# A change to a kernel

A Trainium2 kernel in raw Bass. Each change is traced through the code before it is run; then its result is given, and at the end why.

## The inputs

The reference program's inputs, by name, type and shape:

~~~text
x: float32 [8, 100, 512]
ctx_1024: float32 [8, 722, 512]
L0_xattn_w_q: float32 [512, 512]
L0_xattn_w_k: float32 [512, 512]
L0_xattn_w_v: float32 [512, 512]
L0_xattn_w_o: float32 [512, 512]
L0_ffn_gate_w: float32 [8, 512]
L0_ffn_balance_bias: float32 [8]
L0_ffn_w1: float32 [8, 1024, 512]
L0_ffn_w2: float32 [8, 512, 1024]
L1_xattn_Wq: float32 [512, 512]
L1_xattn_bq: float32 [512]
L1_xattn_Wk: float32 [512, 512]
L1_xattn_bk: float32 [512]
L1_xattn_Wv: float32 [512, 512]
L1_xattn_bv: float32 [512]
L1_xattn_Wo: float32 [512, 512]
L1_xattn_bo: float32 [512]
L1_ffn_Wg: float32 [8, 512]
L1_ffn_ln_scale: float32 [8, 512]
L1_ffn_ln_bias: float32 [8, 512]
L1_ffn_W1: float32 [8, 512, 128]
L1_ffn_b1: float32 [8, 128]
L1_ffn_W2: float32 [8, 128, 512]
L1_ffn_b2: float32 [8, 512]
~~~

## The kernel

This version passes the check below. Parts that the changes do not touch are left out, as marked.

~~~python
from contextlib import ExitStack
import concourse.bass as bass
import numpy as np
from concourse import mybir
NB, TQ, D = 8, 100, 512
NT = NB * TQ
NK = 722
NH, DH = 16, 32
NE = 8
HID0 = 1024
HID1 = 128
P = 128
C = D // P
# ... lines 14 to 18 left out
W_SCALE = 256.0
# ... lines 20 to 27 left out
STEPS = NH + 2
K_UNIT = {(u[1], u[2]): n for n, u in enumerate(UNITS) if u[0] == "K"}
PAIR_LAST = [K_UNIT[(1, 1)], K_UNIT[(3, 1)]]
def pass_steps():
    width = [D if u[0] == "V" else HALF_K for u in UNITS]
    total, done = 3 * C * sum(width), 0
    steps = [[] for _ in range(NH)]
    for u in range(NU):
        for c in range(C):
            for k in range(3):
                done += width[u]
                steps[(done * NH - 1) // total].append((u, c, k))
    return steps
PASSES_AT = pass_steps()
ENDS_AT = [[u for u, c, k in step if (c, k) == (C - 1, 2)] for step in PASSES_AT]
for pair in range(2):
    assert PAIR_LAST[pair] in sum(ENDS_AT[8 * pair + 7:], [])
assert max(map(len, ENDS_AT)) <= 2
def build(nc, a):
# ... lines 47 to 51 left out
    with ctx:
        def sb(name, shape, dt=fp32):
            return ctx.enter_context(nc.sbuf_tensor(name, shape, dt))
        def sem(name):
            return ctx.enter_context(nc.semaphore(name))
# ... lines 57 to 60 left out
        yT = xTf
# ... lines 62 to 81 left out
        red = sb("red", [P, NH // 2, DH])
        rowsum = sb("rowsum", [P, 2, NH])
        rrec = sb("rrec", [P, NH // 2])
# ... lines 85 to 96 left out
        Kst = part(NH * NK // 2, fp16).rearrange("p (h n) -> p h n", h=NH)
        V = [part(KT_TILES * NH * DH, fp16).rearrange("p (t h s d) -> p t h s d", t=KT_TILES, h=NH, s=2)
             for _ in range(2)]
        qst_at = at[0]
        Qst = [part(NH * TQ // 2, fp16).rearrange("p (h q) -> p h q", h=NH) for _ in range(2)]
        pr_at = at[0]
        Pr = [part(KT_TILES * P) for _ in range(2)]
        PT = [part(KT_TILES * P, fp16).rearrange("p (s t q) -> p s t q", s=2, t=KT_TILES) for _ in range(2)]
# ... lines 105 to 113 left out
        w1 = part(C * HID0, fp16).rearrange("p (s c n) -> p s c n", s=2, c=C)
# ... lines 115 to 131 left out
        wf1 = wf.rearrange("p (c n) -> p c n", c=C)
        wfe = wf.rearrange("p (c e n) -> p c e n", c=C, e=NE)
        w1e = w1[:, :, :, :].rearrange("p s c (e n) -> p s c e n", e=NE)
# ... lines 135 to 140 left out
        psum = ctx.enter_context(nc.psum_tensor("psum", [P, 8, 512], fp32))
        S_BANK, T_BANK, O_BANK, J_BANK = 0, 2, 4, 6
        hidden_bias = psum[:, O_BANK, NB * NE:NB * NE + NE]
        LOGITS_OUT = (15, 20)
        SPREAD_BANKS = (O_BANK + 1, J_BANK + 1)
        x_in, ident_in, small_in, bias_in = sem("x_in"), sem("ident_in"), sem("small_in"), sem("bias_in")
        bo_in, bo_add, const_set, bias_split = sem("bo_in"), sem("bo_add"), sem("const_set"), sem("bias_split")
        pad_set, id16_set, lns_scaled = sem("pad_set"), sem("id16_set"), sem("lns_scaled")
        w_in = [sem(f"w_in{k}") for k in range(4)]
        w_hi, w_split, w_scaled = sem("w_hi"), sem("w_split"), sem("w_scaled")
        ln_st, ln_ag, ln_var, ln_rs, ln_out = sem("ln_st"), sem("ln_ag"), sem("ln_var"), sem("ln_rs"), sem("ln_out")
        ts_ps, ts_hi, ts_lo = sem("ts_ps"), sem("ts_hi"), sem("ts_lo")
        ot_ps, ot_hi, ot_lo = sem("ot_ps"), sem("ot_hi"), sem("ot_lo")
        q_ps, q_hi, q_lo = sem("q_ps"), sem("q_hi"), sem("q_lo")
        qst_in = [sem(f"qst_in{k}") for k in range(2)]
        kst_in = [sem(f"kst_in{k}") for k in range(2)]
        ctx_in, ctx_begun, ctx_hi, ctx_split = sem("ctx_in"), sem("ctx_begun"), sem("ctx_hi"), sem("ctx_split")
        ctx0_hi = sem("ctx0_hi")
        proj_ps, proj_hi, proj_lo = sem("proj_ps"), sem("proj_hi"), sem("proj_lo")
        scores, maxed, probs = sem("scores"), sem("maxed"), sem("probs")
        probsT, pt_hi, pt_lo = sem("probsT"), sem("pt_hi"), sem("pt_lo")
        pv, norm_chain, attn_rows, attn_out = sem("pv"), sem("norm_chain"), sem("attn_rows"), sem("attn_out")
# ... lines 163 to 168 stand in the diff
        yt_ps, x_new = sem("yt_ps"), sem("x_new")
        b2_in, b2_hi, b2_split = sem("b2_in"), sem("b2_hi"), sem("b2_split")
        mask_ps, mask_out = sem("mask_ps"), sem("mask_out")
        bh_ps, bh_out, w1m_hi = sem("bh_ps"), sem("bh_out"), sem("w1m_hi")
        out_written = sem("out_written")
        OT_AT = {2 * k: k for k in range(NB - 1)}
        PROD_AT = {2 * k + 2 + i: (k, i) for k in range(NB - 1) for i in range(2)}
        ADD_AT = {2 * k + 4: k for k in range(NB - 1)}
        MOMENTS_AT = {2 * k + 5: k for k in range(NB - 1)}
        APPLY_AT = {2 * k + 6: k for k in range(6)}
        LNT_AT = {2 * k + 7: k for k in range(6)}
        def weight_chunks_at(s, layer, b):
            if b == NB - 2 and 4 <= s < 8:
                return [(layer, 3, s - 4)]
            if b == NB - 2 and layer == 0 and 8 <= s < 12:
                return [(1, 2, s - 8)]
            if b == NB - 1 and layer == 0 and 3 <= s < 11:
                return [(1, (s - 3) // C, (s - 3) % C)]
            return []
        def expert_chunks_at(s, layer, b):
# ... lines 189 to 194 stand in the diff
            return []
        W_ORDER = ((0, 1, 2, 3), (2, 0, 1, 3))
        def w_count(layer, k, c):
            return 16 * layer + 4 * W_ORDER[layer].index(k) + c + 1
        def head(gb, par, h):
            return (gb, par, h) if h >= 0 else (gb - 1, 1 - par, h + NH)
        block = ctx.enter_context(nc.Block())
        @block.sync
        def _(sp):
            def load_weights(layer, k):
                sp.dma_start(Wf[layer][k], a[("wk", "wv", "wq", "wo")[k] + str(layer)]).then_inc(w_in[k], 16)
            def apart():
                sp.wait_ge(x_in, 16)
            def load_ctx(b):
                sp.dma_start(ctxF[:, :, :], a["ctx"][bass.ds(b, 1), :, :, :].rearrange("o p c n -> p (o c) n"))\
                    .then_inc(ctx_in, 16)
            def stack_q(b, par):
                for r in range(3):
                    for j in range(4):
                        src = QT[32 * j:32 * j + 32, r // 2, :, bass.ds(b * TQ, TQ)]
                        sp.dma_start(Qst[par][32 * r:32 * r + 32, j:NH:4, :], src).then_inc(qst_in[par], 16)
# ... lines 216 to 240 left out
            for layer in range(2):
                g0 = layer * NB
                if layer == 1:
                    sp.wait_ge(fw_split, 2 * NE)
# ... lines 245 to 280 left out
                if layer == 0:
# ... lines 282 to 284 left out
                    sp.wait_ge(fw_split, 1)
                    sp.dma_start(wf, a["w2_0"][0]).then_inc(wf_in, 16)
                    with sp.Fori(1, NE) as e:
                        sp.wait_ge(fw_split, 2 * e)
# ... lines 289 to 291 left out
                        sp.wait_ge(fw_split, 2 * e + 1)
# ... lines 293 to 295 left out
                else:
                    sp.dma_start(b2f[0:NE, :], a["b2"]).then_inc(b2_in, 16)
                    sp.wait_ge(fw_split, 2 * NE + 1)
# ... lines 299 to 305 left out
        def _(pool):
            def split_ctx(gb, par):
# ... lines 308 to 311 left out
                nc.gpsimd.tensor_tensor(ctxH[par][:, 1, :, :], ctxF[:, :, :], ctxH[par][:, 0, :, :], ALU.subtract)\
                    .then_inc(ctx_split, 1)
            def norm_root(n, b):
                pool.wait_ge(ln_var, NB * n + b + 1)
                nc.gpsimd.tensor_tensor(rstd[0:TQ, b:b + 1], ve[0:TQ, b:b + 1], mhalf[0:TQ, :], ALU.pow)\
                    .then_inc(ln_rs, 1)
            def norm_roots(n):
                pool.wait_ge(ln_var, NB * n + NB)
                nc.gpsimd.tensor_tensor(rstd[0:TQ, :], ve[0:TQ, :], mhalf[0:TQ, :].broadcast_to([TQ, NB]), ALU.pow)\
                    .then_inc(ln_rs, NB)
            def rescale(weights):
                nc.gpsimd.tensor_scalar(weights, weights, W_SCALE, None, ALU.mult).then_inc(w_scaled, 1)
            def weight_scale(layer, k, c):
                pool.wait_ge(w_in[k], 16 * (layer + 1))
                rescale(Wf[layer][k][:, c, :])
            def w1_scale(k):
                pool.wait_ge(wf_in, 16)
                rescale(wf1[:, k, :])
            def weight_low(layer, k, c):
                pool.wait_ge(w_hi, w_count(layer, k, c))
                nc.gpsimd.tensor_tensor(W[:, k, 1, c, :], Wf[layer][k][:, c, :], W[:, k, 0, c, :], ALU.subtract)\
# ... lines 333 to 341 stand in the diff
                if layer == 1:
                    pool.wait_ge(h_ps, 2 * HT * NE)
                    split_ctx(g0, 0)
                norm_roots(2 * layer)
                split_ctx(g0 + 1, 1)
                with pool.Fori(0, 3) as i:
                    for par in range(2):
                        gb = g0 + 2 * i + par
                        pool.wait_ge(proj_ps, (gb + 1) * NU)
                        split_ctx(gb + 2, par)
                for s in range(STEPS):
# ... lines 353 to 366 stand in the diff
            def bank(k, rows, cols):
                return psum[0:rows, k, 0:cols]
            def rows_transpose(k, b, done):
                for c in range(C):
                    last = nc.tensor.transpose(psum[:, k, c * TQ:(c + 1) * TQ],
                                               tok[0:TQ, b, c * P:(c + 1) * P], ident[0:TQ, 0:TQ])
                last.then_inc(done, 1)
            def three(out, lhs, rhs, first=True, last=True, passes=range(3)):
                n = len(lhs)
                for c in range(n):
                    for k in passes:
                        l_, r_ = lhs[c][k == 2], rhs[c][k == 1]
                        ins = mm(out, l_, r_, start=first and c == 0 and k == 0,
                                 stop=last and c == n - 1 and k == 2)
                return ins
            def xT_of(c, cols):
                return tuple(xT[:, s, c, cols] for s in range(2))
            def queries(layer, us):
                for u in us:
# ... lines 386 to 399 left out
            def project(layer, gb, par, u, c, passes=range(3), static_first=False):
# ... lines 401 to 413 left out
                if UNITS[u][0] == "K":
# ... lines 415 to 422 left out
                    ins = three(
                        out, [(W[:, 0, 0, c, cols], W[:, 0, 1, c, cols])],
                        [tuple(ctxH[par][:, s, c, half * HALF_K:(half + 1) * HALF_K] for s in range(2))], **ends)
                else:
                    t = UNITS[u][1]
                    r = key_rows(t)
                    ins = three(
                        bank(k, r, D), [tuple(ctxH[par][:, s, c, t * P:t * P + r] for s in range(2))],
                        [(W[:, 1, 0, c, :], W[:, 1, 1, c, :])], **ends)
                if c == C - 1 and passes[-1] == 2:
                    ins.then_inc(proj_ps, 1)
            def score(gb, par, h, first):
                if h % 8 == 0:
                    pe.wait_ge(kst_in[h // 8], 192 * (gb + 1))
                if h > 0 or not first:
                    pe.wait_ge(probs, gb * NH + h)
# ... lines 439 to 442 left out
            def probs_transpose(gb, h, first):
                pe.wait_ge(probs, gb * NH + h + 1)
                for k in range(2):
                    if h > 0 or not first:
                        pe.wait_ge(pt_lo, 2 * (gb * NH + h) + k - 1)
# ... lines 448 to 452 left out
            def values(gb, par, h):
                if h == 0:
                    pe.wait_ge(proj_lo, (gb + 1) * NU)
                pe.wait_ge(pt_lo, 2 * (gb * NH + h + 1))
# ... lines 457 to 479 left out
            def output_product(layer, k, half):
                if k == 0 and half == 0:
                    pe.wait_ge(w_split, w_count(layer, 3, 3))
                if half == 0:
                    pe.wait_ge(ot_lo, NB * layer + k + 1)
                    if k > 0:
                        pe.wait_ge(o_add, NB * layer + k)
                cs = (2 * half, 2 * half + 1)
                ins = three(bank(J_BANK + 1, TQ, D), [xT_of(c, slice(k * TQ, (k + 1) * TQ)) for c in cs],
                            [(W[:, 3, 0, c, :], W[:, 3, 1, c, :]) for c in cs], first=half == 0, last=half == 1)
                if half == 1:
                    ins.then_inc(o_ps, 1)
# ... lines 492 to 500 left out
            def attend(layer, gb, par, first=False, more=True):
                pe.wait_ge(qst_in[par], (gb - par) * 96 + 192)
                for s in range(NH if more else STEPS):
                    if s < NH:
                        score(gb, par, s, first)
                    if (s > 0 or not first) and s <= NH:
# ... lines 507 to 509 left out
                    if more:
# ... lines 511 to 514 left out
                    if not more and s in OT_AT:
                        output_transpose(layer, OT_AT[s])
                    if not more and s in LNT_AT:
                        norm_transpose(layer, LNT_AT[s])
                    if not more and layer == 1 and 12 <= s < 16:
                        hidden_biases(2 * (s - 12))
                    if not more and s == 16:
                        for b in range(NB // 2):
                            gate(layer, b)
            def gate(layer, b):
                if b == 0:
                    pe.wait_ge(small_in, 16 * 8)
                    pe.wait_ge(attn_rows, 2 * NB * (layer + 1) - 1)
                if layer == 1 and b == NB // 2:
                    pe.wait_ge(bh_out, 1)
                    pe.wait_ge(g_chain, LOGITS_OUT[0])
                pe.wait_ge(ts_lo, NB * (2 * layer + 1) + b + 1)
                for c in range(C):
                    last = mm(psum[0:TQ, O_BANK, b * NE:(b + 1) * NE], xTf[:, c, b * TQ:(b + 1) * TQ],
                              gateT[:, layer, c, :], start=c == 0, stop=c == C - 1)
                if b == NB - 1 or layer == 1 and b == NB // 2 - 1:
                    last.then_inc(g_ps, 1)
            def hidden_biases(e0):
                if e0 == 0:
                    pe.wait_ge(wf_in, 16 * (2 * NE + 1))
                    pe.wait_ge(attn_rows, 4 * NB - 1)
                for e in (e0, e0 + 1):
                    for c in range(C):
                        last = mm(hidden_bias[:, e:e + 1], wf1[:, c, e * P:(e + 1) * P],
# ... lines 544 to 557 stand in the diff
                        b = 4 * half + k
                        for s in range(splits):
                            last = mm(psum[:, SPREAD_BANKS[n % 2], k * TQ:(k + 1) * TQ],
                                      g_h[0:TQ, s, b, e:e + 1].broadcast_to([TQ, P]), ident16[0:TQ, 0:TQ],
                                      start=s == 0, stop=s == splits - 1)
                    last.then_inc(comb_ps, 1)
            def mask_rows():
                pe.wait_ge(bh_out, 1)
                pe.wait_ge(ts_lo, 4 * NB)
                for half in range(2):
                    for k in range(4):
                        last = mm(psum[0:NE, O_BANK + 2 * half, k * TQ:(k + 1) * TQ], g_c[0:TQ, 4 * half + k, :],
                                  ident[0:TQ, 0:TQ], start=True, stop=True)
                    last.then_inc(mask_ps, 1)
            def expert(xe, first, layer, between):
                pe.wait_ge(fw_split, 2 * xe + 1)
                for n in range(2 * HT):
                    half, j = n // HT, n % HT
                    if not (first and n < 4):
                        pe.wait_ge(h_act, xe * 2 * HT + n - 3)
                    if first and n == HT:
                        pe.wait_ge(ts_lo, NB * (2 * layer + 2))
                    cols = slice(j * P, (j + 1) * P)
                    three(bank(n % 4, P, HALF_T), [(w1[:, 0, c, cols], w1[:, 1, c, cols]) for c in range(C)],
                          [xT_of(c, slice(half * HALF_T, (half + 1) * HALF_T)) for c in range(C)]).then_inc(h_ps, 1)
                    for job in between.get(("h", n), []):
                        job()
                pe.wait_ge(fw_split, 2 * xe + 2)
                for u in range(2 * C):
                    half, m = u // C, u % C
                    if not (first and u < 4):
                        pe.wait_ge(y_mul, xe * 2 * C + u - 3)
                    out = bank(4 + u % 4, P, HALF_T)
                    cols = slice(half * HALF_T, (half + 1) * HALF_T)
                    if layer == 1:
                        for s in range(2):
                            mm(out, b2h[0:NE, s, m * P:(m + 1) * P], maskT[0:NE, cols], start=s == 0, stop=False)
                    for j in range(HT):
                        if m == 0:
                            pe.wait_ge(h_lo, xe * 2 * HT + half * HT + j + 1)
                        ins = three(out, [(w2[:, 0, j, m * P:(m + 1) * P], w2[:, 1, j, m * P:(m + 1) * P])],
                                    [tuple(hc[:, s, j, cols] for s in range(2))],
                                    first=j == 0 and layer == 0, last=j == HT - 1)
                    ins.then_inc(y_ps, 1)
                    for job in between.get(("y", u), []):
                        job()
            def y_rows(layer, b):
                if layer == 0:
                    pe.wait_ge(y_add, 2 + 2 * C * NE)
# ... lines 607 to 610 left out
                for c in range(C):
                    last = nc.tensor.transpose(psum[0:TQ, T_BANK + b % 2, c * P:(c + 1) * P],
                                               yT[:, c, b * TQ:(b + 1) * TQ], ident[:, :])
                last.then_inc(yt_ps, 1)
            pe.wait_ge(const_set, 1)
            for layer in range(2):
# ... lines 617 to 637 left out
                pe.wait_ge(pad_set, layer + 1)
                attend(layer, g0, 0, first=True)
                with pe.Fori(0, 2) as i:
                    attend(layer, g0 + 2 * i + 1, 1)
                    attend(layer, g0 + 2 * i + 2, 0)
                attend(layer, g0 + NB - 3, 1)
                attend(layer, g0 + NB - 2, 0)
                attend(layer, g0 + NB - 1, 1, more=False)
                def last_rows():
                    output_transpose(layer, NB - 1)
                def last_product():
                    norm_transpose(layer, NB - 2)
                    output_product(layer, NB - 1, 0)
                    output_product(layer, NB - 1, 1)
                    for b in range(4, NB - 1):
                        gate(layer, b)
                def last_norm():
                    norm_transpose(layer, NB - 1)
                def last_gate():
# ... lines 657 to 664 stand in the diff
                    def before_output():
                        pe.wait_ge(comb_out, 32)
# ... lines 667 to 674 stand in the diff
        @block.scalar
        def _(act):
            copy = ACT.Copy
            def weight_high(layer, k, c, scale=W_SCALE):
                if c == 0:
                    act.wait_ge(w_in[k], 16 * (layer + 1))
                nc.scalar.activation(W[:, k, 0, c, :], Wf[layer][k][:, c, :], copy, scale=scale).then_inc(w_hi, 1)
            def block_high(c, e):
                if c == 0 and e == 0:
                    act.wait_ge(wf_in, 16 * (2 * NE + 1))
                    act.wait_ge(lns_scaled, 1)
                nc.scalar.activation(w1e[:, 0, c, e, :], wfe[:, c, e, :], copy, scale=lnsT[:, c, e:e + 1])\
                    .then_inc(w1m_hi, 1)
            def norm_high(n, b, k, keep):
                act.wait_ge(ts_ps, NB * n + b + 1)
                src = psum[:, k, 0:C * TQ].rearrange("p (c t) -> p c t", c=C)
                if keep:
                    nc.scalar.activation(xTf[:, :, b * TQ:(b + 1) * TQ], src, copy)
                nc.scalar.activation(xT[:, 0, :, b * TQ:(b + 1) * TQ], src, copy).then_inc(ts_hi, 1)
# ... lines 694 to 705 left out
            def unit_high(gb, par, u, very_first=False):
# ... lines 707 to 713 left out
                else:
                    t = UNITS[u][1]
                    r = key_rows(t)
                    out, src = V[par][0:r, t, :, 0, :], psum[0:r, k, :].rearrange("p (h d) -> p h d", h=NH)
                nc.scalar.activation(out, src, copy, scale=UNSCALE).then_inc(proj_hi, 1)
            def probabilities(gb, par, h):
                act.wait_ge(maxed, gb * NH + h + 1)
# ... lines 721 to 724 left out
            def probsT_high(gb, h, first):
                if h >= 2 or not first:
                    act.wait_ge(pv, gb * NH + h - 1)
                for k in range(2):
                    act.wait_ge(probsT, 2 * (gb * NH + h) + k + 1)
# ... lines 730 to 732 left out
            def attend(layer, b, gb, par, first=False, more=True):
                last_batch = not more
                for s in range(NH if more else STEPS + 1):
                    if s == 0 and not first:
                        for u in ENDS_AT[NH - 1]:
                            unit_high(gb, par, u)
                    if s > 0 and more:
                        for u in ENDS_AT[s - 1]:
                            unit_high(gb + 1, 1 - par, u)
                    if last_batch and s - 1 in OT_AT:
                        output_high(layer, OT_AT[s - 1])
                    if last_batch and s - 1 in LNT_AT:
                        norm_high(2 * layer + 1, LNT_AT[s - 1], J_BANK, True)
                    if (s > 0 or not first) and s <= NH:
                        probsT_high(*head(gb, par, s - 1)[::2], first)
                    if s < NH:
                        probabilities(gb, par, s)
                    for lay, k, c in weight_chunks_at(s, layer, b):
                        if last_batch:
                            n = 4 * k + c
                            act.wait_ge(w_scaled, n + 1)
                        weight_high(lay, k, c, 1.0 if last_batch else W_SCALE)
                    for c, e in expert_blocks_at(s, layer, b):
                        block_high(c, e)
# ... lines 757 to 764 stand in the diff
            def w1_high(xe, k, scale=W_SCALE):
                piece_high(xe, 0, w1[:, 0, k, :], wf1[:, k, :], scale)
# ... lines 767 to 775 stand in the diff
            def expert0(xe, first):
                if not first:
                    for k in range(C):
                        w1_high(xe, k)
                for n in range(2 * HT):
                    half, j = n // HT, n % HT
                    act.wait_ge(h_ps, xe * 2 * HT + n + 1)
                    if not (first and n < 4):
                        act.wait_ge(h_lo, xe * 2 * HT + n - 3)
                    src = psum[:, n % 4, 0:HALF_T]
                    nc.scalar.activation(hs[n % 4], src, ACT.Silu, scale=UNSCALE)
                    nc.scalar.activation(hc[:, 0, j, half * HALF_T:(half + 1) * HALF_T], src, ACT.Silu,
                                         scale=UNSCALE).then_inc(h_act, 1)
                    if first and n in (0, 2):
                        norm_high(1, NB - 2 + n // 2, J_BANK, True)
                    if first and n == 4:
# ... lines 792 to 800 stand in the diff
                xe = NE
                def high(n):
                    half, j = n // HT, n % HT
                    act.wait_ge(h_mul, xe * 2 * HT + n + 1 - 2 * HT * NE)
                    nc.scalar.activation(hc[:, 0, j, half * HALF_T:(half + 1) * HALF_T], hp[n % 2], copy)\
                        .then_inc(h_hi, 1)
                def gelu(n):
                    j = n % HT
                    act.wait_ge(h_ps, xe * 2 * HT + n + 1)
                    if n >= 2:
                        act.wait_ge(h_mul, n - 1)
                    nc.scalar.activation(hs[n % 2], psum[:, n % 4, 0:HALF_T], ACT.Gelu, scale=UNSCALE,
                                         bias=biasH[:, j:j + 1]).then_inc(h_act, 1)
                act.wait_ge(bh_out, 1)
                gelu(0)
                norm_high(3, NB - 2, J_BANK, True)
                gelu(1)
# ... lines 818 to 830 stand in the diff
                                                 psum[0:NE, O_BANK + 2 * half, 0:HALF_T], copy).then_inc(mask_out, 1)
                    if n >= 8 and n % 2 == 0:
                        w2_high(xe, n // 2 - 4)
                high(2 * HT - 1)
            for layer in range(2):
                g0 = layer * NB
                def units(us):
                    for u in us:
                        unit_high(g0, 0, u, very_first=layer == 0)
                if layer == 0:
                    act.wait_ge(ctx_in, 16)
                    for c in range(C):
                        nc.scalar.activation(ctxH[0][:, 0, c, :], ctxF[:, c, :], copy).then_inc(ctx0_hi, 1)
                    for k in (0, 1):
                        for c in range(C):
                            weight_high(0, k, c)
                    act.wait_ge(w_split, w_count(0, 1, 3))
                units(range(0, 6))
                if layer == 0:
                    act.wait_ge(ident_in, 16)
                    nc.scalar.activation(ident16[:, :], ident[:, :], copy).then_inc(id16_set, 1)
# ... lines 852 to 865 left out
                attend(layer, NB - 1, g0 + NB - 1, 1, more=False)
# ... lines 867 to 874 left out
        def _(dve):
            v = nc.vector
            def low(out, src, scale, high):
                return v.scalar_tensor_tensor(out, src, scale, high, ALU.mult, ALU.subtract)
# ... lines 879 to 881 left out
            def block_low(c, e):
                dve.wait_ge(w1m_hi, NE * c + e + 1)
                ins = low(w1e[:, 1, c, e, :], wfe[:, c, e, :], lnsT[:, c, e:e + 1], w1e[:, 0, c, e, :])
                if c == C - 1 and e == NE - 1:
                    ins.then_inc(fw_split, 1)
# ... lines 887 to 897 left out
            def norm_apply(n, b):
                dve.wait_ge(ln_rs, NB * n + b + 1)
                v.tensor_scalar(tok[0:TQ, b, :], x[0:TQ, b, :], mv[0:TQ, b, 0:1], rstd[0:TQ, b:b + 1],
                                ALU.subtract, ALU.mult).then_inc(ln_out, 1)
# ... lines 902 to 911 left out
            def output_add(layer, b):
# ... lines 913 to 915 left out
                v.scalar_tensor_tensor(x[0:TQ, b, :], psum[0:TQ, J_BANK + 1, :], UNSCALE, x[0:TQ, b, :],
                                       ALU.mult, ALU.add).then_inc(o_add, 1)
            def output_stats(layer, b):
                dve.wait_ge(o_add, NB * layer + b + 1)
# ... lines 920 to 927 left out
            def unit_low(gb, par, u):
                dve.wait_ge(proj_hi, gb * NU + u + 1)
                k = J_BANK + u % 2
                if UNITS[u][0] == "K":
                    _, g, half = UNITS[u]
                    cols = slice(half * HALF_K, (half + 1) * HALF_K)
                    low(KT[:, 1, g, cols], psum[:, k, 0:HALF_K], UNSCALE, KT[:, 0, g, cols]).then_inc(proj_lo, 1)
                else:
                    t = UNITS[u][1]
                    r = key_rows(t)
                    low(V[par][0:r, t, :, 1, :], psum[0:r, k, :].rearrange("p (h d) -> p h d", h=NH), UNSCALE,
                        V[par][0:r, t, :, 0, :]).then_inc(proj_lo, 1)
            def row_max(gb, h):
                dve.wait_ge(scores, gb * NH + h + 1)
                v.tensor_reduce(negmax[0:TQ, h % 2:h % 2 + 1], psum[0:TQ, S_BANK:S_BANK + 2, 0:HALF_K], AX.XY, ALU.max,
                                negate=True).then_inc(maxed, 1)
            def probsT_low(gb, h):
                for k in range(2):
                    dve.wait_ge(pt_hi, 2 * (gb * NH + h) + k + 1)
# ... lines 947 to 949 left out
            def normalise(layer, b, gb, par, half):
                n = 2 * gb + half
                dve.wait_ge(pv, gb * NH + 8 * half + 8)
# ... lines 953 to 961 left out
                dve.wait_ge(attn_rows, 2 * gb + 2)
                rows = tok[0:TQ, bass.ds(b, 1), :].rearrange("q o d -> q (o d)")
                v.tensor_tensor(rows, rows, bvB[0:TQ, :], ALU.add).then_inc(attn_out, 1)
            def finish_rows(layer, b, gb, par):
                normalise(layer, b, gb, par, 1)
                if layer == 1:
                    value_bias(b, gb)
            def attend(layer, b, gb, par, first=False, more=True, split_out=False):
                last_batch = not more
                for s in range(NH if more else STEPS + 1):
                    if last_batch and s in ADD_AT:
                        output_add(layer, ADD_AT[s])
                    if s < NH:
                        row_max(gb, s)
                    if last_batch and s - 1 in OT_AT:
                        output_low(layer, OT_AT[s - 1])
                    if last_batch and s - 1 in LNT_AT:
                        norm_low(2 * layer + 1, LNT_AT[s - 1], J_BANK)
                    if s == 0 and not first:
# ... lines 981 to 990 stand in the diff
                        normalise(layer, b, gb, par, 0)
                    if last_batch:
                        if s in ADD_AT:
                            output_stats(layer, ADD_AT[s])
                        if s in MOMENTS_AT:
                            norm_moments(2 * layer + 1, MOMENTS_AT[s])
                            norm_variance(2 * layer + 1, MOMENTS_AT[s])
                        if s in APPLY_AT:
                            norm_apply(2 * layer + 1, APPLY_AT[s])
                    if split_out:
                        for chunk in weight_chunks_at(s, layer, NB - 2):
                            weight_low(*chunk)
# ... lines 1003 to 1008 stand in the diff
                for b in bs:
                    last = v.max(g_m[0:TQ, b, :], src[0:TQ, b, :])
                last.then_inc(g_chain, 1)
                dve.wait_ge(g_chain, n + 1)
                for b in bs:
                    last = v.max_index(g_i[0:TQ, b, :], g_m[0:TQ, b, :], src[0:TQ, b, :])
                last.then_inc(g_chain, 1)
                dve.wait_ge(g_chain, n + 2)
                rows = slice(bs[0], bs[-1] + 1)
                v.tensor_copy(g_f[0:TQ, rows, :], g_i[0:TQ, rows, :]).then_inc(g_chain, 1)
                dve.wait_ge(g_chain, n + 3)
            full = [TQ, NB, NE]
            expert_ids = eid[0:TQ, :, :].broadcast_to(full)
            logits = psum[0:TQ, O_BANK, 0:NB * NE].rearrange("q (b e) -> q b e", b=NB)
            def route_two():
                dve.wait_ge(g_exp, 1)
                v.tensor_scalar(g_1[0:TQ, :, :], g_e[0:TQ, :, :], 1.0, None, ALU.add).then_inc(g_chain, 1)
                dve.wait_ge(g_chain, 1)
# ... lines 1027 to 1046 left out
                v.tensor_tensor(g_h[0:TQ, 1, :, :], g_c[0:TQ, :, :], g_h[0:TQ, 0, :, :], ALU.subtract)\
                    .then_inc(g_done, 1)
            def logits_out(half):
                rows = slice(4 * half, 4 * half + 4)
                dve.wait_ge(g_ps, 2 + half)
                v.tensor_copy(g_s[0:TQ, rows, :], logits[:, rows, :]).then_inc(g_chain, 1)
            def route_one(half):
# ... lines 1054 to 1058 left out
                ids = eid[0:TQ, :, :].broadcast_to([TQ, 4, NE])
                best = g_f[0:TQ, rows, 0:1].broadcast_to([TQ, 4, NE])
                v.tensor_tensor(g_c[0:TQ, rows, :], ids, best, ALU.is_equal).then_inc(g_chain, 1)
                v.tensor_tensor(g_h[0:TQ, 0, rows, :], ids, best, ALU.is_equal).then_inc(g_done, 1)
            def y_scale(xe, u):
                half, m = u // C, u % C
                dve.wait_ge(y_add, xe * 2 * C + u + 1)
                dve.wait_ge(y_ps, xe * 2 * C + u + 1)
                gates = comb[:, bass.ds(xe, 1), half * HALF_T:(half + 1) * HALF_T].rearrange("p o t -> p (o t)")
                v.scalar_tensor_tensor(ytmp[u % 2], psum[:, 4 + u % 4, 0:HALF_T], UNSCALE, gates, ALU.mult, ALU.mult)\
                    .then_inc(y_mul, 1)
            def y_sum(xe, u):
                half, m = u // C, u % C
                cols = slice(half * HALF_T, (half + 1) * HALF_T)
                dve.wait_ge(y_mul, xe * 2 * C + u + 1)
                v.tensor_tensor(yT[:, m, cols], yT[:, m, cols], ytmp[u % 2], ALU.add).then_inc(y_add, 1)
            def y_pieces(xe, us):
                for u in us:
                    y_scale(xe, u)
# ... lines 1078 to 1085 stand in the diff
            def w2_low(xe, k, done):
                dve.wait_ge(fw_hi, done)
                ins = low(w2[:, 1, 2 * k:2 * k + 2, :].rearrange("p j n -> p (j n)"),
                          wf[:, 2 * k * D:(2 * k + 2) * D], W_SCALE,
                          w2[:, 0, 2 * k:2 * k + 2, :].rearrange("p j n -> p (j n)"))
                if k == C - 1:
                    ins.then_inc(fw_split, 1)
            def last_rows(layer):
                output_add(layer, NB - 1)
                output_stats(layer, NB - 1)
                norm_moments(2 * layer + 1, NB - 1)
                norm_variance(2 * layer + 1, NB - 1)
                norm_apply(2 * layer + 1, NB - 1)
            def expert0(xe, first):
                if not first:
                    for k in range(C):
                        w1_low(xe, k)
                        y_pieces(xe - 1, (2 * k, 2 * k + 1))
                for n in range(2 * HT):
                    half, j = n // HT, n % HT
                    dve.wait_ge(h_act, xe * 2 * HT + n + 1)
                    cols = slice(half * HALF_T, (half + 1) * HALF_T)
                    v.tensor_tensor(hc[:, 1, j, cols], hs[n % 4], hc[:, 0, j, cols], ALU.subtract).then_inc(h_lo, 1)
                    if first and n == 0:
                        norm_low(1, NB - 2, J_BANK)
                    if first and n == 1:
                        last_rows(0)
                    if first and n == 2:
                        norm_low(1, NB - 1, J_BANK)
                    if first and n == 3:
# ... lines 1116 to 1122 stand in the diff
                        k = n // 2 - 4
                        w2_low(xe, k, 8 * xe + 4 + k + 1)
            def expert1():
                def low_half(n):
                    half, j = n // HT, n % HT
                    cols = slice(half * HALF_T, (half + 1) * HALF_T)
                    dve.wait_ge(h_hi, n + 1)
                    v.tensor_tensor(hc[:, 1, j, cols], hp[n % 2], hc[:, 0, j, cols], ALU.subtract).then_inc(h_lo, 1)
                dve.wait_ge(bh_ps, 1)
                v.tensor_tensor(biasH[:, :], hidden_bias, b1T[:, :], ALU.add).then_inc(bh_out, 1)
                logits_out(0)
                norm_low(3, NB - 2, J_BANK)
                last_rows(1)
                route_one(0)
                norm_low(3, NB - 1, J_BANK)
                dve.wait_ge(b2_hi, 1)
                low(b2h[0:NE, 1, :], b2f[0:NE, :], W_SCALE, b2h[0:NE, 0, :]).then_inc(b2_split, 1)
                for n in range(2 * HT):
                    half, j = n // HT, n % HT
                    dve.wait_ge(h_act, NE * 2 * HT + n + 1)
                    dve.wait_ge(comb_out, 16 + n + 1)
# ... lines 1144 to 1171 left out
            for layer in range(2):
                g0 = layer * NB
                n0 = 2 * layer
                def unit(u):
                    unit_low(g0, 0, u)
                if layer == 0:
                    for c in range(C):
                        dve.wait_ge(ctx0_hi, c + 1)
                        ins = v.tensor_tensor(ctxH[0][:, 1, c, :], ctxF[:, c, :], ctxH[0][:, 0, c, :], ALU.subtract)
                    ins.then_inc(ctx_split, 1)
# ... lines 1182 to 1222 left out
                for k in range(2):
                    v.memset(Pr[k][0:TQ, NK:KT_TILES * P], 0.0)
                    ins = v.memset(PT[k][:, :, :, TQ:P], 0.0)
                ins.then_inc(pad_set, 1)
# ... lines 1227 to 1234 left out
                attend(layer, NB - 1, g0 + NB - 1, 1, more=False)
# ... lines 1236 to 1242 left out
                else:
                    expert1()
                    for us, bs in ((range(0, 6), range(0, 4)), (range(6, 8), range(4, 8))):
                        for u in us:
                            half, m = u // C, u % C
                            dve.wait_ge(y_ps, 2 * C * NE + u + 1)
                            v.tensor_scalar(yT[:, m, half * HALF_T:(half + 1) * HALF_T], psum[:, 4 + u % 4, 0:HALF_T],
# ... lines 1250 to 1252 left out
def kernel(x, ctx_1024, L0_xattn_w_q, L0_xattn_w_k, L0_xattn_w_v, L0_xattn_w_o, L0_ffn_gate_w,
# ... lines 1254 to 1284 left out
    for name, value in arrays.items():
# ... lines 1286 to 1292 left out
~~~

## The check

Each version is built for the chip and then run in the instruction-level simulator with its race detector on. The run must end, and the outputs must be finite and agree with the reference within bounds. A version can fail by a data race, a semaphore race, a deadlock, NaN or inf, wrong values, a read of memory that it has not written, or a refusal by the build. The simulator fills memory that was never written with NaN and refuses most reads of bytes that still belong to an earlier tile.

## Change 1, to the kernel above

~~~diff
--- before.py
+++ after.py
@@ -163,6 +163,7 @@
         o_ps, o_add = sem("o_ps"), sem("o_add")
         g_ps, g_pre, g_exp, g_chain, g_done = sem("g_ps"), sem("g_pre"), sem("g_exp"), sem("g_chain"), sem("g_done")
         comb_ps, comb_out = sem("comb_ps"), sem("comb_out")
+        w1_begun = sem("w1_begun")
         wf_in, fw_hi, fw_split = sem("wf_in"), sem("fw_hi"), sem("fw_split")
         h_ps, h_act, h_mul, h_hi, h_lo = sem("h_ps"), sem("h_act"), sem("h_mul"), sem("h_hi"), sem("h_lo")
         y_ps, y_mul, y_add = sem("y_ps"), sem("y_mul"), sem("y_add")
@@ -189,6 +190,11 @@
             if layer == 0 and b == NB - 1 and 12 <= s < 16:
                 return [s - 12]
             return []
+        SPREAD_AT = ({9: range(0, 2), 10: range(2, 4), 11: range(4, 6), 12: range(6, 8), 13: range(8, 10),
+                      14: range(10, 13), 15: range(13, 16)},
+                     {3: range(0, 3), 4: range(3, 5), 5: range(5, 8), 6: range(8, 11), 7: range(11, 13),
+                      8: range(13, 16)})
+        POOL_CHUNKS = C // 2
         def expert_blocks_at(s, layer, b):
             if layer == 1 and b == NB - 1 and 3 <= s < 11:
                 return [(n // NE, n % NE) for n in range(4 * (s - 3), 4 * (s - 2))]
@@ -333,9 +339,7 @@
                     .then_inc(w_split, 1)
             def w1_low(k):
                 pool.wait_ge(fw_hi, k + 1)
-                ins = nc.gpsimd.tensor_tensor(w1[:, 1, k, :], wf1[:, k, :], w1[:, 0, k, :], ALU.subtract)
-                if k == C - 1:
-                    ins.then_inc(fw_split, 1)
+                nc.gpsimd.tensor_tensor(w1[:, 1, k, :], wf1[:, k, :], w1[:, 0, k, :], ALU.subtract).then_inc(w1_begun, 1)
             pool.wait_ge(const_set, 1)
             for layer in range(2):
                 g0 = layer * NB
@@ -353,14 +357,19 @@
                     for chunk in weight_chunks_at(s + 1, layer, NB - 1):
                         weight_scale(*chunk)
                     for k in expert_chunks_at(s + 1, layer, NB - 1):
-                        w1_scale(k)
+                        if k < POOL_CHUNKS:
+                            w1_scale(k)
                     for chunk in weight_chunks_at(s, layer, NB - 1):
                         weight_low(*chunk)
                     for k in expert_chunks_at(s, layer, NB - 1):
-                        w1_low(k)
+                        if k < POOL_CHUNKS:
+                            w1_low(k)
                     if s in MOMENTS_AT:
                         norm_root(2 * layer + 1, MOMENTS_AT[s])
                 norm_root(2 * layer + 1, NB - 1)
+                if layer == 0:
+                    pool.wait_ge(g_ps, 1)
+                    nc.gpsimd.memset(yT[:, :, :], 0.0).then_inc(y_add, 2)
         @block.tensor
         def _(pe):
             mm = nc.tensor.matmul
@@ -544,14 +553,15 @@
                                   lnbT[:, c, e:e + 1], start=c == 0, stop=c == C - 1)
                 if e0 == NE - 2:
                     last.then_inc(bh_ps, 1)
-            def spread_gates(layer, half):
-                pe.wait_ge(g_done, 1 if layer == 0 else 2 + half)
-                pe.wait_ge(id16_set, 1)
-                if half == 0:
-                    pe.wait_ge(o_add, NB * (layer + 1))
+            def spread_gates(layer, ns):
                 splits = 2 if layer == 0 else 1
-                for e in range(NE):
-                    n = half * NE + e
+                for n in ns:
+                    half, e = n // NE, n % NE
+                    if e == 0:
+                        pe.wait_ge(g_done, 1 if layer == 0 else 2 + half)
+                    if n == 0:
+                        pe.wait_ge(id16_set, 1)
+                        pe.wait_ge(o_add, NB * (layer + 1))
                     if n >= 2:
                         pe.wait_ge(comb_out, 16 * layer + n - 1)
                     for k in range(4):
@@ -657,8 +667,8 @@
                     gate(layer, NB - 1)
                 tail = {("h", 0): [last_rows], ("h", 1): [last_product], ("h", 2): [last_norm], ("h", 3): [last_gate]}
                 if layer == 0:
-                    expert(0, True, 0, {**tail, ("h", 9): [lambda: spread_gates(0, 0), lambda: spread_gates(0, 1)],
-                                        ("h", 15): [lambda: pe.wait_ge(comb_out, 16)]})
+                    spread = {("h", n): [lambda ns=ns: spread_gates(0, ns)] for n, ns in SPREAD_AT[0].items()}
+                    expert(0, True, 0, {**tail, **spread})
                     with pe.Fori(1, NE) as e:
                         expert(e, False, 0, {})
                 else:
@@ -667,8 +677,9 @@
                         pe.wait_ge(mask_out, 2)
                         pe.wait_ge(b2_split, 1)
                     expert(NE, True, 1, {
-                        **tail, ("h", 3): [last_gate, lambda: spread_gates(1, 0)],
-                        ("h", 6): [lambda: spread_gates(1, 1), mask_rows],
+                        **tail, ("h", 3): [last_gate, lambda: spread_gates(1, SPREAD_AT[1][3])],
+                        **{("h", n): [lambda ns=ns: spread_gates(1, ns)] for n, ns in SPREAD_AT[1].items() if n > 3},
+                        ("h", 9): [mask_rows],
                         ("h", 15): [before_output],
                         ("y", 5): [lambda b=b: y_rows(1, b) for b in range(4)],
                         ("y", 7): [lambda b=b: y_rows(1, b) for b in range(4, 8)]})
@@ -757,8 +768,11 @@
                     for k in expert_chunks_at(s, layer, b):
                         if k == 0:
                             act.wait_ge(w_split, w_count(1, 1, 3))
-                        act.wait_ge(w_scaled, 2 * C + k + 1)
-                        w1_high(0, k, 1.0)
+                        if k < POOL_CHUNKS:
+                            act.wait_ge(w_scaled, 2 * C + k + 1)
+                            w1_high(0, k, 1.0)
+                        else:
+                            w1_high(0, k)
             def piece_high(xe, which, out, src, scale=W_SCALE):
                 act.wait_ge(wf_in, 16 * (2 * xe + which + 1))
                 nc.scalar.activation(out, src, copy, scale=scale).then_inc(fw_hi, 1)
@@ -767,9 +781,9 @@
             def w2_high(xe, k):
                 piece_high(xe, 1, w2[:, 0, 2 * k:2 * k + 2, :],
                            wf[:, 2 * k * D:(2 * k + 2) * D].rearrange("p (j n) -> p j n", j=2))
-            def comb_out_of(layer, half):
-                for e in range(NE):
-                    n = half * NE + e
+            def comb_out_of(layer, ns):
+                for n in ns:
+                    half, e = n // NE, n % NE
                     act.wait_ge(comb_ps, 16 * layer + n + 1)
                     nc.scalar.activation(comb[:, e, half * HALF_T:(half + 1) * HALF_T],
                                          psum[:, SPREAD_BANKS[n % 2], 0:HALF_T], copy).then_inc(comb_out, 1)
@@ -792,9 +806,8 @@
                         act.wait_ge(g_pre, 1)
                         nc.scalar.activation(g_e[0:TQ, :, :], g_e[0:TQ, :, :], ACT.Exp, scale=-1.0)\
                             .then_inc(g_exp, 1)
-                    if first and n == 9:
-                        comb_out_of(0, 0)
-                        comb_out_of(0, 1)
+                    if first and n in SPREAD_AT[0]:
+                        comb_out_of(0, SPREAD_AT[0][n])
                     if n >= 8 and n % 2 == 0:
                         w2_high(xe, n // 2 - 4)
             def expert1():
@@ -818,13 +831,14 @@
                 act.wait_ge(b2_in, 16)
                 nc.scalar.activation(b2h[0:NE, 0, :], b2f[0:NE, :], copy, scale=W_SCALE).then_inc(b2_hi, 1)
                 norm_high(3, NB - 1, J_BANK, True)
-                comb_out_of(1, 0)
+                comb_out_of(1, SPREAD_AT[1][3])
                 high(0)
                 for n in range(2, 2 * HT):
                     gelu(n)
                     high(n - 1)
-                    if n == 6:
-                        comb_out_of(1, 1)
+                    if n + 2 in SPREAD_AT[1]:
+                        comb_out_of(1, SPREAD_AT[1][n + 2])
+                    if n == 7:
                         for half in range(2):
                             act.wait_ge(mask_ps, half + 1)
                             nc.scalar.activation(maskT[0:NE, half * HALF_T:(half + 1) * HALF_T],
@@ -981,10 +995,13 @@
                         for u in ENDS_AT[NH - 1]:
                             unit_low(gb, par, u)
                     if s > 0 and more:
-                        for u in ENDS_AT[s - 1]:
+                        for u in ENDS_AT[s - 1][:1]:
                             unit_low(gb + 1, 1 - par, u)
                     if (s > 0 or not first) and s <= NH:
                         probsT_low(*head(gb, par, s - 1)[::2])
+                    if s > 0 and more:
+                        for u in ENDS_AT[s - 1][1:]:
+                            unit_low(gb + 1, 1 - par, u)
                     if s == 2 and not first:
                         finish_rows(layer, b - 1, gb - 1, 1 - par)
                     if s == 11:
@@ -1003,6 +1020,9 @@
                     if last_batch:
                         for c, e in expert_blocks_at(s, layer, NB - 1):
                             block_low(c, e)
+                        if s == NH:
+                            for k in range(POOL_CHUNKS, C * (layer == 0)):
+                                w1_low(0, k, first=True)
                 if last_batch:
                     finish_rows(layer, b, gb, par)
             def find_top(n, src, bs=range(NB)):
@@ -1078,8 +1098,10 @@
                     if u % 2 == 1:
                         y_sum(xe, u - 1)
                         y_sum(xe, u)
-            def w1_low(xe, k):
+            def w1_low(xe, k, first=False):
                 dve.wait_ge(fw_hi, 8 * xe + k + 1)
+                if first and k == C - 1:
+                    dve.wait_ge(w1_begun, POOL_CHUNKS)
                 ins = low(w1[:, 1, k, :], wf1[:, k, :], W_SCALE, w1[:, 0, k, :])
                 if k == C - 1:
                     ins.then_inc(fw_split, 1)
@@ -1116,7 +1138,6 @@
                         dve.wait_ge(g_ps, 1)
                         v.tensor_tensor(g_e[0:TQ, :, :], logits, bal[0:TQ, :, :].broadcast_to(full), ALU.add)\
                             .then_inc(g_pre, 1)
-                        v.memset(yT[:, :, :], 0.0).then_inc(y_add, 2)
                     if first and n == 4:
                         route_two()
                     if n >= 8 and n % 2 == 0:
~~~

### Trace

1. Hunks in order.
 - New semaphore `w1_begun`.
 - New table `SPREAD_AT` (layer 0: h steps 9 to 15; layer 1: 3 to 8) and `POOL_CHUNKS` = 4 // 2 = 2.
 - Pool `w1_low` now increments `w1_begun` rather than `fw_split`.
 - Pool scales and splits only chunks 0 and 1, and in layer 0 then does the `yT` memset (`y_add` += 2).
 - `spread_gates` takes a list of n. It writes PSUM banks `SPREAD_BANKS` = (5, 7).
 - PE jobs: layer 0 loses `("h", 15): [lambda: pe.wait_ge(comb_out, 16)]`. Layer 1 spreads over h3 to h8, and `mask_rows` moves to h9.
 - ACT: chunks 2 and 3 of w1 use `W_SCALE`; `comb_out_of` takes a list; the mask copy is at n == 7.
 - DVE: the second `unit_low` of a step follows `probsT_low`; `w1_low(0, k, first=True)` runs at s == 16; the `yT` memset is removed.

2. Does `w1_begun` order the Pool halves? Pool increments it for k = 0 and 1, reaching 2. DVE waits `w1_begun` >= 2 only for k = 3, the op that raises `fw_split` to 1. Its own k = 2 op is earlier in the strict FIFO of VectorE. PE waits `fw_split` >= 1, so all four low halves are written before the matmuls read `w1`. The `wf` reload by sync waits on the same value, after every reader. This closes.

3. Are the scales and counts consistent? Layer 0's last batch has eight weight chunks in s 3 to 10, so `w_scaled` is 8. ACT waits 2 * 4 + k + 1 = 9 and 10 for k = 0, 1, and Pool supplies exactly those. For k = 2, 3 ACT multiplies by 256, and DVE computes `wf1 * W_SCALE - high`, which matches. `piece_high` waits `wf_in` >= 16 first and increments `fw_hi` to 3 and 4, the values DVE awaits. In layer 1 the DVE range is `range(2, 0)`, empty. The operands are SBUF tensors at partition 0, the form `w1_low` used already.

4. Can DVE's new wait at s = 16 stall the loop? ACT issues chunk 3 at s = 15; Pool does chunk 1 at s = 13, after `norm_root` values that DVE gives by s = 11. Neither needs DVE beyond s = 16, so there is no cycle.

5. The moved memset: `yT` is `xTf`. Pool waits `g_ps` >= 1, raised by the last matmul of `gate(0, 7)`. TensorE matmuls finish in program order, so every gate read of `xTf` is past. Each gate also waits its `ts_lo`, hence the `norm_high` writes. `y_scale(0, 0)` waits `y_add` >= 1, u = 1 waits 2, both met only by the memset; u = 2 needs 3, from `y_sum(0, 0)`. `y_sum` follows on the same queue. Pool's next layer-1 work waits on `h_ps`, which needs nothing more from Pool. Ordered.

6. The `unit_low` reorder: a second unit now waits behind `probsT_low` for head s-1. ACT does both `unit_high` calls before `probsT_high`, and PE makes the transposes of that head with no later projection before them in the printed lines. PE's bank waits inside `project` are left out; no fault is visible.

7. Layer 0 spreading, waits by number. h9: n = 0, 1 with no `comb_out` wait. h10: n = 2, 3 wait 1 and 2, given by ACT at its n = 9. h14: n = 10, 11, 12 wait 9, 10, 11; the 11 comes from ACT at its own n = 14, which needs only `h_ps` 15, already raised. h15: n = 13, 14, 15 wait 12, 13, 14. There is no deadlock.

8. The removed wait held `comb_out` >= 16 before the second product. Is the same order given by something else? After the last job PE has seen `comb_out` >= 14 only. The copies of n = 14 (bank `SPREAD_BANKS[0]` = 5) and n = 15 (bank 7) are ACT reads still open. Then `expert` runs `out = bank(4 + u % 4, P, HALF_T)`: u = 1 writes bank 5, u = 3 writes bank 7.

9. Candidates that might order them:
 - `pe.wait_ge(fw_split, 2)`: raised by DVE `w2_low(0, 3)` at its n = 14, after `fw_hi` 8. ACT raises that with `w2_high(0, 3)` at its n = 14, following copies 10 to 12. Copies 13 to 15 are in ACT's n = 15, later. It does not cover them.
 - `pe.wait_ge(y_mul, ...)`: skipped by `if not (first and u < 4)` for u = 0 to 3.
 - `pe.wait_ge(h_lo, ...)`: only when m == 0. For u = 0 it asks 1 to 8, long met; 9 to 16 come at u = 4, and even `h_lo` 16 follows only ACT's silu of n = 15, not the copies after it.
 - `start` on the first matmul is no wait.
 So nothing orders ACT's read of bank 5 for n = 14 before PE's u = 1 write, nor bank 7 for n = 15 before u = 3.

10. What the accesses touch: both cover all 128 partitions and columns 0 to HALF_T of the same bank. The Trainium skill's PSUM page says that a TensorE write and a ScalarE read of one bank and quadrant must be kept apart by a semaphore and that the hardware does not arbitrate. In a usual run u = 0 (24 matmuls) may give ACT time, but time is not order.

11. `comb` itself: `y_scale` reads it with no `comb_out` wait. Expert 0 needs n = 0 and n = 8, covered by PE's wait of 14 and then `y_ps`. Entries 14 and 15 are for experts 6 and 7, whose matmuls wait on ACT work far later. This is safe.

12. Layer 1: `before_output` still waits `comb_out` >= 32, so its banks are closed before the output product. ACT at n = 4 waits for spreads 8 to 10 from h6, which need `g_done` 3. Where DVE runs `route_one(1)` is in left-out lines, so a stall there cannot be judged. The mask at h9 needs `h_act` up to n = 5 (128 + 6), while ACT waits for it only after `gelu(7)`. Fine.

13. Weighing: the fault of step 9 comes in layer 0, before anything in layer 1, and is present on every schedule as a missing edge that a race detector tracks. The unseen lines give no `expert` wait, as that function is printed in full. The forecast is a PSUM data race between ACT's last two gate copies and PE's first output tiles in banks 5 and 7.

Verdict before the run: it fails with a data race (chance of passing: 12 in 100).

### Result

The version failed with a data race.

~~~text
PsumBankConflict: PSUM bank conflict (core 0): PE WRITE(psum) and the earlier Activation READ(psum) both use PSUM bank 5, partitions 0-31, and nothing orders them: the earlier instruction is Activation instruction #625 and engine PE is only synchronized with Activation instructions through #624.
Prior Instruction I-12535 : ACT Activation wait:S[comb_ps]>=15 out=[dt.float32@arena_set+21392:[[28144, 128], [1, 400]]] in=[dt.float32@psum_set+2560:[[4096, 128], [1, 400]], 0, 1, 0] func=ActivationFunctionType.Copy  update:S[comb_out]++1
Current Instruction I-5494 :  PE Matmult out=[dt.float32@psum_set+2560:[[4096, 128], [1, 400]]] in=[dt.float16@arena_set+19584:[[56288, 128], [1, 400]], dt.float16@arena_set+45312:[[56288, 128], [1, 128]]] start_tensor_calc=True stop_tensor_calc=False tile_size=(128, 128) tile_position=(0, 0) 
~~~

## Trying a fix

Steps 8 and 9 found this. Activation #625, waiting `comb_ps` >= 15, is the n = 14 copy; PE's Matmult at offset 2560 is u = 1 in bank 5. PE needs `comb_out` 15 there, and 16 before u = 3 uses bank 7.

~~~diff
--- before.py
+++ after.py
@@ -669,5 +669,6 @@
                 if layer == 0:
                     spread = {("h", n): [lambda ns=ns: spread_gates(0, ns)] for n, ns in SPREAD_AT[0].items()}
-                    expert(0, True, 0, {**tail, **spread})
+                    expert(0, True, 0, {**tail, **spread, ("y", 0): [lambda: pe.wait_ge(comb_out, 15)],
+                                        ("y", 2): [lambda: pe.wait_ge(comb_out, 16)]})
                     with pe.Fori(1, NE) as e:
                         expert(e, False, 0, {})
~~~

The jobs run after u = 0 and u = 2, so each wait precedes the first write of bank 5 or 7. ACT makes both copies at its n = 15 from spreads PE has already issued, so neither wait closes a cycle. DVE's later reads of `comb` inherit the order through `y_ps`. The remaining risk is a second fault in layer 1, where the place of `route_one(1)` is left out and ACT now waits for spread 8 earlier. Chance of passing: 86 in 100.

The patched version passed the check.

The run confirms the fault and shows no second one; the layer 1 stall that the forecast feared did not come, though the patched version was not run on a chip. The waits for 15 and 16 cure the fault with no more order than banks 5 and 7 need, and the spreading stays. They give up PE's freedom to start u = 1 and u = 3 before ACT's last copies. One wait for 16 after the `("h", 15)` spread would also do, but would hold u = 0 too.

## Why change 1 failed

The Trainium skill's PSUM page gives the rule: a TensorE write and a ScalarE read of one bank and quadrant collide if they overlap, and the hardware does not arbitrate. Before the change, layer 0's `("h", 15): [lambda: pe.wait_ge(comb_out, 16)]` held the second product until every copy was done. A chip is exposed if they overlap; u = 0 may usually hide it (not run).

The trace in hindsight. Steps 8 and 9 decided it and hold: they counted 14 as PE's last `comb_out` value and then ruled out `fw_split`, `y_mul` and `h_lo` one by one. The bank 7 pair of n = 15 and u = 3 was not reached in the failing run; the patched version's wait for 16 covers it.

Step 6 rested on left-out lines of `project` and `attend`, and step 12 left `route_one(1)` open for the same reason. The patched version passes with both pieces of code unchanged, so neither fails the check.

Step 7 is wrong in one word: ACT's n = 14 does not need only `h_ps` 15. That iteration also waits for `h_lo` 11, and its copy of n = 10 waits for `comb_ps` 11. Neither depends on spread 12, so the finding of no deadlock stands.

To carry over. When the wait after a loop of PSUM producers is removed, compare the last count the producer waits for with the last count the readers give, and see which later write reuses each bank still being read.
